# A change to a kernel

A Trainium2 kernel in raw Bass. Each change is traced through the code before it is run; then its result is given, and at the end why.

## The inputs

From the reference program:

~~~python
kernel_name = 'mk_gnn_resnorm_d4_gnn_r8_1ff638'
~~~

The reference program's inputs, by name, type and shape:

~~~text
x: float32 [6250, 256]
src: int32 [100000]
dst: int32 [100000]
L0_gnn_W1: float32 [256, 256]
L0_gnn_att_src1: float32 [4, 64]
L0_gnn_att_dst1: float32 [4, 64]
L0_gnn_b1: float32 [256]
L0_gnn_W2: float32 [256, 64]
L0_gnn_att_src2: float32 [1, 64]
L0_gnn_att_dst2: float32 [1, 64]
L0_gnn_b2: float32 [64]
L0_gnn_Wf: float32 [64, 256]
L0_gnn_bf: float32 [256]
L1_gnn_W1: float32 [256, 128]
L1_gnn_a1: float32 [1, 256]
L1_gnn_W2: float32 [256, 128]
L1_gnn_a2: float32 [1, 256]
L2_gnn_Wq: float32 [256, 256]
L2_gnn_bq: float32 [256]
L2_gnn_Wk: float32 [256, 256]
L2_gnn_bk: float32 [256]
L2_gnn_Wv: float32 [256, 256]
L2_gnn_bv: float32 [256]
L2_gnn_Wo: float32 [256, 256]
L2_gnn_bo: float32 [256]
L3_gnn_W1: float32 [256, 128]
L3_gnn_b1: float32 [128]
L3_gnn_g1: float32 [128]
L3_gnn_be1: float32 [128]
L3_gnn_W2: float32 [128, 64]
L3_gnn_b2: float32 [64]
L3_gnn_g2: float32 [64]
L3_gnn_be2: float32 [64]
L3_gnn_Wfc: float32 [448, 256]
L3_gnn_bfc: float32 [256]
~~~

## The kernel

This version passes the check below. Parts that the changes do not touch are left out, as marked.

~~~python
import concourse.bass as bass
from concourse import mybir
from concourse.alu_op_type import AluOpType as ALU
from contextlib import ExitStack
F32 = mybir.dt.float32
BF16 = mybir.dt.bfloat16
I32 = mybir.dt.int32
ACT = mybir.ActivationFunctionType
AX = mybir.AxisListType
P = 128
N = 6250
E = 100000
D = 256
WIN = -(-N // P)
NW = WIN + 1
# ... lines 16 to 18 left out
UN = 8
# ... lines 20 to 30 left out
class Group:
# ... lines 32 to 34 left out
    def plus(self, n):
        return self.i * UN + (self.k + n)
    def slot(self, n):
        return self.k % n
    def turn(self, n):
        return self.i * (UN // n) + self.k // n
    def exists(self):
        return not isinstance(self.i, int) or 0 <= self.i * UN + self.k < NG
def wait(eng, sem, count):
    if isinstance(count, int) and count <= 0:
        return
    eng.wait_ge(sem, count)
class Link:
    def __init__(self, eng, sem):
        self.eng, self.sem, self.n = eng, sem, 0
# ... lines 50 to 53 left out
def apart(eng, sem, count, passed):
    wait(eng, sem, count)
    eng.sem_inc(passed, 1)
def bc(ap, shape):
    return ap.to_broadcast(shape)
class Memory:
# ... lines 60 to 67 left out
    def sb(self, name, shape, dt=F32):
        return self.stack.enter_context(self.nc.sbuf_tensor(f"{self.stage}_{name}", shape, dt))
    def ps(self, name, shape, dt=F32):
        return self.stack.enter_context(self.nc.psum_tensor(f"{self.stage}_{name}", shape, dt))
    def sem(self, name):
        sem = self.nc.alloc_semaphore(f"{self.stage}_{name}")
        self.sems.append(sem)
        return sem
def constants(nc, m, c):
    c.ident = m.sb("ident", [P, P])
    c.ident16 = m.sb("ident16", [P, P], BF16)
# ... lines 79 to 87 left out
    with nc.Block() as block:
        @block.gpsimd
        def _(pool):
# ... lines 91 to 94 left out
            link(pool.tensor_copy(c.ident16[:, :], c.ident[:, :]))
            for h in range(4):
                link(pool.tensor_scalar(c.big16[:, h, :], c.ident[:, :], BIG, None, ALU.mult))
# ... lines 98 to 107 left out
def sort_edges(nc, c, stage, key_d, other_d, records_d, keep, keys_d=None):
    with ExitStack() as stack:
# ... lines 110 to 129 left out
        ps = m.ps("sums", [P, 2, 256])
        s_in, s_fill, s_back = m.sem("in"), m.sem("fill"), m.sem("back")
        s_pool, s_dve, s_total, s_summed = m.sem("pool"), m.sem("dve"), m.sem("total"), m.sem("summed")
        s_staged, s_scattered = m.sem("staged"), [m.sem(f"scattered{h}") for h in range(2)]
        s_keys = m.sem("keys")
        s_loop, s_base, s_passed = m.sem("loop"), m.sem("base"), m.sem("passed")
        TURNS = EC // (2 * SB)
        A, B = 5, 2
        with nc.Block() as block:
# ... lines 139 to 152 left out
            def _(pool):
# ... lines 154 to 157 left out
                with pool.Fori(0, TURNS) as i:
                    for h in range(2):
                        apart(pool, s_staged, i * 2 + (h + 1), s_passed)
# ... lines 161 to 171 left out
            def _(dve):
# ... lines 173 to 177 left out
                with dve.Fori(0, WIN) as w:
# ... lines 179 to 181 left out
                    dve.tensor_tensor_scan(run[:, :], hit[:, :], bc(c.zero[0:EP, :], [EP, EC]), 0.0, ALU.add, ALU.add).then_inc(s_loop, 1)
                    dve.wait_ge(s_loop, w * A + 2)
                    dve.tensor_copy(total[0:EP, bass.ds(w, 1)], run[:, EC - 1:EC]).then_inc(s_loop, 1)
                    dve.tensor_tensor(hit[:, :], hit[:, :], run[:, :], ALU.mult).then_inc(s_loop, 1)
                    dve.wait_ge(s_loop, w * A + 4)
                    dve.tensor_tensor(rank[:, :], rank[:, :], hit[:, :], ALU.add).then_inc(s_loop, 1)
# ... lines 188 to 190 left out
                link(dve.tensor_scalar(groups[:, :], ps[:, 1, 0:WIN], float(GE - 1), None, ALU.add))
# ... lines 192 to 194 left out
                link(dve.tensor_tensor_scan(ends[:, :], groups[:, :], bc(c.zero[:, :], [P, WIN]), 0.0, ALU.add, ALU.add))
                link(dve.tensor_tensor(offset[:, :], ends[:, :], groups[:, :], ALU.subtract))
                link(dve.tensor_scalar(offset[:, :], offset[:, :], float(GE), -1.0, ALU.mult, ALU.add))
                link(dve.tensor_tensor(offset[0:EP, :], offset[0:EP, :], ps[0:EP, 0, 0:WIN], ALU.add))
                with dve.Fori(0, WIN) as w:
                    dve.tensor_scalar(hit[:, :], winf[:, :], c.lane[0:EP, bass.ds(w, 1)], offset[0:EP, bass.ds(w, 1)],
                                      ALU.is_equal, ALU.mult).then_inc(s_base, 1)
                    dve.wait_ge(s_base, w * B + 1)
                    dve.tensor_tensor(rank[:, :], rank[:, :], hit[:, :], ALU.add).then_inc(s_base, 1)
# ... lines 204 to 207 left out
                link(dve.scalar_tensor_tensor(hit[:, :], run[:, :], -float(P), rank[:, :], ALU.mult, ALU.add))
                link(dve.scalar_tensor_tensor(hit[:, :], hit[:, :], float(NSLOT), run[:, :], ALU.mult, ALU.add))
# ... lines 210 to 218 left out
                for w in range(WIN):
                    link(dve.scalar_tensor_tensor(windowf[:, :], number[:, :], ends[:, w:w + 1], windowf[:, :], ALU.is_ge, ALU.add))
# ... lines 221 to 227 left out
                if keys_d is not None:
                    link(dve.tensor_scalar(keyed[:, :], back[:, :, 1], 0.0, float(PAD_ROW + 1), ALU.is_lt, ALU.mult))
                    dve.tensor_tensor(keyed[:, :], keyed[:, :], back[:, :, 1], ALU.add).then_inc(s_keys, 1)
# ... lines 231 to 233 left out
                link(dve.scalar_tensor_tensor(
                    keep.place[:, :].rearrange("p (g j) -> p g j", j=2), bc(windowf[:, :].rearrange("p (g j) -> p g j", j=1), [P, NG, 2]),
                    -float(P), keep.place[:, :].rearrange("p (g j) -> p g j", j=2), ALU.mult, ALU.add))
def linear(nc, c, stage, sources, weights, bias, width, drain_v, drain_a, tables=(), table_by=""):
    with ExitStack() as stack:
        m = Memory(nc, stack, stage)
        K = len(sources)
        turned = m.sb("turned", [P, 2, K, P])
# ... lines 242 to 246 left out
        s_fetched, s_t, s_turned, s_product, s_v, s_a, s_passed = (m.sem(x) for x in ("fetched", "t", "turned", "product", "v", "a", "passed"))
        s_stored = [m.sem(f"stored{b}") for b in range(2)]
        cuts = [(a, min(a + 512, width)) for a in range(0, width, 512)]
        with nc.Block() as block:
            @block.tensor
            def _(pe):
                def turn(w, b):
                    wait(pe, s_turned, w - 1)
                    apart(pe, s_fetched, w + 1, s_passed)
                    for k, (x, c0, n) in enumerate(sources):
                        last = pe.transpose(ps_t[b][0:n, k * P:(k + 1) * P], fetched[:, b, k, 0:n], c.ident[:, :])
                    last.then_inc(s_t, 1)
                def product(w, b):
                    pe.wait_ge(s_turned, w + 1)
                    if drain_v is not None:
                        wait(pe, s_v, w - 1)
                    if drain_a is not None:
                        wait(pe, s_a, w - 1)
                    for a0, a1 in cuts:
                        for k, (x, c0, n) in enumerate(sources):
                            last = pe.matmul(ps_o[b][:, a0:a1], turned[0:n, b, k, :], weights[k][0:n, a0:a1],
                                             start=k == 0, stop=k == K - 1 and bias is None)
                        if bias is not None:
                            last = pe.matmul(ps_o[b][:, a0:a1], c.ones[0:1, :], bias[0:1, a0:a1], start=False, stop=True)
                    last.then_inc(s_product, 1)
                turn(0, 0)
                turn(1, 1)
                product(0, 0)
                turn(2, 0)
                product(1, 1)
                with pe.Fori(1, NW // 2 - 1) as i:
                    turn(i * 2 + 1, 1)
                    product(i * 2, 0)
                    turn(i * 2 + 2, 0)
                    product(i * 2 + 1, 1)
                turn(NW - 1, 1)
                product(NW - 2, 0)
                product(NW - 1, 1)
            @block.scalar
            def _(act):
                def copy(w, b):
                    act.wait_ge(s_t, w + 1)
                    wait(act, s_product, w - 1)
                    for k, (x, c0, n) in enumerate(sources):
                        last = act.activation(turned[0:n, b, k, :], ps_t[b][0:n, k * P:(k + 1) * P], ACT.Copy)
                    last.then_inc(s_turned, 1)
                def drain(w, b):
# ... lines 294 to 296 left out
                    if "a" in table_by:
                        wait(act, s_stored[b], (w // 2) * (16 * len(tables)) if isinstance(w, int) else (w - b) * (8 * len(tables)))
                    drain_a(act, ps_o[b], w, tile[:, b, :]).then_inc(s_a, 1)
                copy(0, 0)
                copy(1, 1)
                drain(0, 0)
                copy(2, 0)
                drain(1, 1)
                with act.Fori(1, NW // 2 - 1) as i:
                    copy(i * 2 + 1, 1)
                    drain(i * 2, 0)
                    copy(i * 2 + 2, 0)
                    drain(i * 2 + 1, 1)
                copy(NW - 1, 1)
# ... lines 311 to 313 left out
            def _(dve):
                def drain(w, b):
# ... lines 316 to 318 left out
                    if "v" in table_by:
                        wait(dve, s_stored[b], (w // 2) * (16 * len(tables)) if isinstance(w, int) else (w - b) * (8 * len(tables)))
                    drain_v(dve, ps_o[b], w, tile[:, b, :]).then_inc(s_v, 1)
                def fetch(w, b):
                    wait(dve, s_t, w - 1)
                    for k, (x, c0, n) in enumerate(sources):
                        last = dve.tensor_copy(fetched[:, b, k, 0:n], x[:, bass.ds(w, 1), c0:c0 + n].rearrange("p a n -> p (a n)"))
                    last.then_inc(s_fetched, 1)
                fetch(0, 0)
                fetch(1, 1)
                fetch(2, 0)
                drain(0, 0)
                fetch(3, 1)
                drain(1, 1)
                with dve.Fori(1, NW // 2 - 1) as i:
                    fetch(i * 2 + 2, 0)
                    drain(i * 2, 0)
                    fetch(i * 2 + 3, 1)
                    drain(i * 2 + 1, 1)
                drain(NW - 2, 0)
                drain(NW - 1, 1)
            if tables:
                @block.sync
                def _(sp):
                    def store(w, b):
                        if "v" in table_by:
                            sp.wait_ge(s_v, w + 1)
                        if "a" in table_by:
                            sp.wait_ge(s_a, w + 1)
                        for table, c0, n in tables:
                            rows = table.rearrange("(w p) n -> w p n", p=P)
                            sp.dma_start(rows[bass.ds(w, 1), :, :].rearrange("w p n -> (w p) n"), tile[:, b, c0:c0 + n]).then_inc(s_stored[b], 16)
                    with sp.Fori(0, NW // 2) as i:
                        store(i * 2, 0)
                        store(i * 2 + 1, 1)
                    for b in range(2):
                        sp.wait_ge(s_stored[b], 16 * len(tables) * (NW // 2))
class EdgeSemaphores:
    def __init__(self, m):
        self.keys = m.sem("keys")
        self.index = m.sem("index")
        self.onehot = m.sem("onehot")
        self.transposed = m.sem("transposed")
        self.turned = m.sem("turned")
        self.at_node = m.sem("at_node")
        self.added_up = m.sem("added_up")
        self.product = m.sem("product")
        self.logit = m.sem("logit")
# ... lines 367 to 372 stand in the diff
        self.kept = m.sem("kept")
        self.fade = m.sem("fade")
        self.at_peak = m.sem("at_peak")
# ... lines 376 to 381 stand in the diff
        self.ready = m.sem("ready")
        self.passed = m.sem("passed")
        self.distance = m.sem("distance")
        self.passed_dve = m.sem("passed_dve")
def edge_pass(nc, c, stage, order, table, width, acc, R, kind, H=1, C=0, node=None, value_c0=0, count=False, biggest=None, keys=None, query_table=None, buffer=None):
    with ExitStack() as stack:
        m = Memory(nc, stack, stage)
        GS = 8
        guarded = kind in ("gat", "dot")
        weighted = kind != "sum"
        dot = kind == "dot"
        HC = H * C
        OS = UN if weighted else 4
        index = m.sb("index", [P, GS, 2], I32)
        if dot:
            key = m.sb("key", [P, NSLOT + 2 * UN], I32)
            key_index = m.sb("key_index", [P, GS, 2], I32)
            rows = buffer[:, 0:GS * 2 * width].rearrange("p (g j n) -> p g j n", j=2, n=width)
            query = buffer[:, GS * 2 * width:GS * 2 * (width + HC)].rearrange("p (g j n) -> p g j n", j=2, n=HC)
        else:
            rows = m.sb("rows", [P, GS, 2, width])
        onehot = m.sb("onehot", [P, OS, 2, P])
        if weighted:
# ... lines 405 to 411 stand in the diff
            ps_n = m.ps("ps_n", [P, 2, 256])
        if guarded:
            distance = m.sb("distance", [P, 2, P])
            away = m.sb("away", [P, 4, 2, P], BF16)
            logit16 = m.sb("logit16", [P, 2, 2, H], BF16)
# ... lines 417 to 432 stand in the diff
            most = max(lag for lag, _ in stages)
            def turn(i, k0=0, k1=UN):
                windows = None
                if engine_type is not None:
                    _, windows = nc.values_load_multi_w_load_instructions(
                        order.window[0:1, bass.ds(i * UN, UN + LEAD)], engines=(engine_type,), min_val=0, max_val=NW - 1,
                        skip_runtime_bounds_check_because="a window's number is a count of windows, at most WIN")
                for k in range(k0, k1):
                    for lag, what in stages:
                        g = Group(i, k - lag, windows)
                        if g.exists():
                            what(g)
            turn(0)
            with eng.Fori(1, NG // UN) as i:
                turn(i)
            turn(NG // UN, 0, most)
        with nc.Block() as block:
            if dot:
                @block.sync
                def _(sp):
                    sp.dma_start(key[:, 0:NSLOT], keys).then_inc(s.keys, 16)
# ... lines 454 to 460 stand in the diff
                            pool.indirect_dma_start(
                                out=query[:, g.slot(GS), j, :], out_offset=None, in_=query_table,
                                in_offset=bass.IndirectOffsetOnAxis(ap=key_index[:, g.slot(GS), j:j + 1], axis=0),
                            ).then_inc(s_rows[g.slot(GS)], 16)
                        pool.indirect_dma_start(
# ... lines 466 to 472 stand in the diff
                    pe.wait_ge(s.onehot, g.plus(1))
                    wait(pe, s.turned, g.plus(0))
                    for j in range(2):
                        last = pe.transpose(ps_t[:, j, 0:P], onehot[:, g.slot(OS), j, :], c.ident[:, :])
                    last.then_inc(s.transposed, 1)
                def of_node(g):
                    pe.wait_ge(s.turned, g.plus(1))
                    wait(pe, s.added_up, g.plus(0))
                    for j in range(2):
                        last = pe.matmul(ps_n[:, j, 0:3 * H], turned[:, g.slot(4), j, :],
                                         node[:, bass.ds(g.window, 1), 0:3 * H].rearrange("p a n -> p (a n)"), start=True, stop=True)
                    last.then_inc(s.at_node, 1)
# ... lines 485 to 494 stand in the diff
                    wait(pe, s.argument, g.plus(0))
                    for j in range(2):
                        last = pe.matmul(ps_e[:, j, 0:H], turned[:, g.slot(4), j, :], peak16[:, g.slot(4), :], start=True, stop=True)
# ... lines 498 to 511 stand in the diff
                elif guarded:
                    steps(pe, [(1, transpose), (4, of_peak), (3, spread), (2, of_node), (5, sum_edges)], mybir.EngineType.PE)
                elif weighted:
                    steps(pe, [(1, transpose), (2, of_node), (4, sum_edges)], mybir.EngineType.PE)
                else:
                    steps(pe, [(0, sum_edges)])
            @block.scalar
            def _(act):
                def mark(g):
                    wait(act, s.onehot, g.plus(0))
                    for j in range(2):
                        act.activation(distance[:, j, :], c.lane[:, :], ACT.Abs, scale=-1.0,
                                       bias=order.place[:, bass.ds(g.plus(0) * 2 + j, 1)]).then_inc(s.distance, 1)
                    wait(act, s.summed, g.plus(1 - OS))
                    act.wait_ge(s.distance, g.plus(1) * 2)
                    act.activation(onehot[:, g.slot(OS), :, :], distance[:, :, :], ACT.Relu, scale=-1.0, bias=1.0).then_inc(s.onehot, 1)
                def weight(g):
                    w = summand[:, g.slot(2), :, 0:H * (C + 1)].rearrange("p j (h c) -> p j h c", h=H)[:, :, :, C]
                    wait(act, s.summed, g.plus(-1))
                    if guarded:
                        act.wait_ge(s.argument, g.plus(1))
                        act.activation(w, argument[:, g.slot(2), :, :], ACT.Exp).then_inc(s.weight, 1)
# ... lines 534 to 542 stand in the diff
                    wait(act, s.at_peak if guarded else s.at_node, g.plus(-3))
                    if guarded:
                        wait(act, s.peak, g.plus(-3))
# ... lines 546 to 552 stand in the diff
            def _(dve):
                def stage_index(g):
                    if dot:
                        dve.tensor_copy(key_index[:, g.slot(GS), :], key[:, bass.ds(g.plus(GS) * 2, 2)])
                    dve.tensor_copy(index[:, g.slot(GS), :], order.row[:, bass.ds(g.plus(GS) * 2, 2)]).then_inc(s.index, 1)
                def mark(g):
                    wait(dve, s.summed, g.plus(1 - OS))
                    dve.tensor_tensor(onehot[:, g.slot(OS), :, :], bc(c.lane[:, :].rearrange("p (j n) -> p j n", j=1), [P, 2, P]),
                                      bc(order.place[:, bass.ds(g.plus(0) * 2, 2)].rearrange("p (j n) -> p j n", n=1), [P, 2, P]),
                                      ALU.is_equal).then_inc(s.onehot, 1)
                def logits(g):
                    arrived(dve, g)
# ... lines 565 to 580 stand in the diff
                def maximum(g):
                    now = biggest[:, bass.ds(g.window, 1), 0:H].rearrange("p a h -> p (a h)")
                    wait(dve, s.kept, g.plus(0))
# ... lines 584 to 590 stand in the diff
                    last.then_inc(s.peak, 1)
                    dve.wait_ge(s.peak, g.plus(1))
                    dve.tensor_scalar(peak16[:, g.slot(4), :], peak[:, g.slot(4), :], 1.0, None, ALU.mult).then_inc(s.peak16, 1)
                    dve.tensor_tensor(drop[:, g.slot(2), :], before[:, g.slot(2), :], peak[:, g.slot(4), :], ALU.subtract).then_inc(s.drop, 1)
                    dve.tensor_scalar(now, peak[:, g.slot(4), :], 1.0, None, ALU.mult).then_inc(s.kept, 1)
                def subtract(g):
# ... lines 597 to 617 stand in the diff
                    dve.wait_ge(s.keys, 16)
                    dve.memset(key[:, NSLOT:], PAD_ROW).then_inc(s.ready, 1)
                    for k in range(GS):
                        dve.tensor_copy(key_index[:, k, :], key[:, 2 * k:2 * k + 2])
                for k in range(GS):
                    dve.tensor_copy(index[:, k, :], order.row[:, 2 * k:2 * k + 2]).then_inc(s.index, 1)
                if count:
                    dve.memset(summand[:, :, :, R - 1:R], 1.0).then_inc(s.ready, 1)
                    dve.wait_ge(s.ready, 1)
# ... lines 627 to 633 stand in the diff
    return x[:, 0:NW * n].rearrange("p (w n) -> p w n", n=n)
def keep_valid(link, dve, c, x):
    n = x.shape[2]
    link(dve.tensor_tensor(x[:, LAST:NW, :], x[:, LAST:NW, :], bc(c.valid[:, :].rearrange("p (w n) -> p w n", n=1), [P, 2, n]), ALU.mult))
def normalize(link, dve, c, x, scratch, small):
    mean, var = small[:, 0, :], small[:, 1, :]
    def wide(a):
        return bc(a.rearrange("p (w n) -> p w n", n=1), [P, NW, D])
    link(dve.tensor_reduce(mean, x, AX.X, ALU.add))
    link(dve.tensor_scalar(mean, mean, 1.0 / D, None, ALU.mult))
    link(dve.tensor_tensor(x, x, wide(mean), ALU.subtract))
    link(dve.tensor_tensor(scratch, x, x, ALU.mult))
    link(dve.tensor_reduce(var, scratch, AX.X, ALU.add))
    link.asked(dve.tensor_scalar(var, var, 1.0 / D, EPS, ALU.mult, ALU.add))
    link(dve.tensor_tensor(x, x, wide(var), ALU.mult))
    keep_valid(link, dve, c, x)
def inverse_root(pool, minus_half, x):
    return pool.tensor_tensor(x, x, bc(minus_half, [P, x.shape[1]]), ALU.pow)
def on_vector(nc, c, stage, loads, work, root=None):
    with ExitStack() as stack:
        m = Memory(nc, stack, stage)
        s_loaded, s_step, s_ask, s_root = (m.sem(x) for x in ("loaded", "step", "ask", "root"))
        with nc.Block() as block:
            if root is not None:
                @block.gpsimd
                def _(pool):
                    pool.wait_ge(s_ask, 1)
                    inverse_root(pool, c.minus_half[:, :], root).then_inc(s_root, 1)
            @block.sync
            def _(sp):
                for to, frm in loads:
                    sp.dma_start(to, frm).then_inc(s_loaded, 16)
            @block.vector
            def _(dve):
                if loads:
                    dve.wait_ge(s_loaded, 16 * len(loads))
                link = Link(dve, s_step)
                def asked(ins):
                    ins.then_inc(s_ask, 1)
# ... lines 673 to 679 left out
def fold(link, dve, w, c0, a, H, C, to, scratch):
    n = H * C
    for k in range(2):
        link(dve.tensor_tensor(scratch[:, 0:n], w[:, k, c0:c0 + n], a, ALU.mult))
        link(dve.tensor_reduce(w[:, k, to:to + H], scratch[:, 0:n].rearrange("p (h c) -> p h c", h=H), AX.X, ALU.add))
# ... lines 685 to 688 left out
def gnn_kernel(nc, x, src, dst,
# ... lines 690 to 693 left out
    records = [nc.dram_tensor(f"records_{n}", [P, NSLOT, 2], I32, kind="Internal").ap() for n in ("dst", "src")]
    tables = {n: nc.dram_tensor(f"table_{n}", [NPAD, n], F32, kind="Internal").ap() for n in (264, 66, 258, 256, 512, 128, 64)}
    def drain(eng, to, frm, scale=1.0):
        if eng is nc.vector or not hasattr(eng, "activation"):
            return eng.tensor_copy(to, frm)
        return eng.activation(to, frm, ACT.Copy, scale=scale)
    with ExitStack() as stack:
# ... lines 701 to 707 left out
        kept = {n: (nc.dram_tensor(f"kept_row_{n}", [P, NSLOT + 2 * UN], I32, kind="Internal").ap(),
                    nc.dram_tensor(f"kept_place_{n}", [P, NSLOT], F32, kind="Internal").ap(),
                    nc.dram_tensor(f"kept_window_{n}", [P, WT], I32, kind="Internal").ap()) for n in ("dst", "src")}
        def move_order(name, load):
            s_moved = m.sem(f"moved_{name}_{load}")
            with nc.Block() as block:
                @block.sync
                def _(sp):
                    for d, t in zip(kept[name], (order.row, order.place, order.window)):
                        to, frm = (t[:, :], d) if load else (d, t[:, :])
                        sp.dma_start(to, frm).then_inc(s_moved, 16)
                    sp.wait_ge(s_moved, 48)
        keys = nc.dram_tensor("keys", [P, NSLOT], I32, kind="Internal").ap()
# ... lines 721 to 725 left out
        X = m.sb("X", [P, NW * D])
# ... lines 727 to 734 left out
        x3, y3 = all_windows(X), all_windows(Y)
        def wide(a, *shape):
            return bc(a, [P, NW, *shape])
        def at(t, w, n, c0=0, c1=None):
            return t[:, bass.ds(w * n + c0, (n if c1 is None else c1) - c0)]
        with ExitStack() as st:
# ... lines 741 to 750 left out
            on_vector(nc, c, "a1w", [
                (x3[:, 0:LAST, :], x[0:LAST * P, :].rearrange("(w p) n -> p w n", p=P)),
                (X[0:VALID, LAST * D:(LAST + 1) * D], x[LAST * P:N, :]),
# ... lines 754 to 757 left out
            R = 4 * 65 + 1
            def drain_v(dve, ps, w, tile):
                dve.tensor_copy(at(acc, w, R, 0, 260).rearrange("p (h c) -> p h c", h=4)[:, :, 0:64], ps[:, 0:256].rearrange("p (h c) -> p h c", h=4))
                return dve.tensor_copy(nodes[:, bass.ds(w, 1), :].rearrange("p a n -> p (a n)"), ps[:, 256:264])
            def drain_a(act, ps, w, tile):
                return act.activation(tile[:, 0:264], ps[:, 0:264], ACT.Copy)
            linear(nc, c, "a1l", [(x3, 0, P), (x3, P, P)], [W[:, 0, :], W[:, 1, :]], None, 264, drain_v, drain_a, [(tables[264], 0, 264)], "a")
        def split_nodes(link, dve, c0, H):
            rest = nodes[:, :, c0:c0 + H]
            for k in range(3):
                part = node_parts[:, :, k * H:(k + 1) * H]
                link(dve.tensor_scalar(part, rest, 1.0, None, ALU.mult))
                if k < 2:
                    link(dve.tensor_tensor(rest, rest, part, ALU.subtract))
        def self_loops(tag, H, C, R, ones):
            with ExitStack() as st:
# ... lines 774 to 776 left out
                a = acc[:, 0:NW * R].rearrange("p (w r) -> p w r", r=R)
                with nc.Block() as block:
# ... lines 779 to 783 left out
                    def _(dve):
                        link = Link(dve, s_step)
                        link(dve.tensor_tensor(own, nodes[:, :, 0:H], nodes[:, :, H:2 * H], ALU.add))
                        link(dve.scalar_tensor_tensor(own, own, 0.2, own, ALU.mult, ALU.max))
                        link(dve.tensor_scalar(rounded[:, :, 0:H], own, 1.0, None, ALU.mult))
                        link(dve.tensor_scalar(biggest[:, :, 0:H], rounded[:, :, 0:H], 1.0, None, ALU.mult))
                        dve.tensor_tensor(excess, own, biggest[:, :, 0:H], ALU.subtract).then_inc(s_excess, 1)
                        split_nodes(link, dve, H, H)
                        link(dve.memset(a[:, :, 0:H * (C + 1)].rearrange("p w (h c) -> p w h c", h=H)[:, :, :, C], 1.0))
                        if ones:
                            link(dve.memset(a[:, :, R - 1:R], 1.0))
                        dve.wait_ge(s_weights, 1)
                        for h in range(H):
                            part = a[:, :, h * (C + 1):(h + 1) * (C + 1)]
                            link(dve.tensor_tensor(part, part, wide(excess[:, :, h:h + 1], C + 1), ALU.mult))
        self_loops("a1s", 4, 64, R, True)
        edge_pass(nc, c, "a1e", order, tables[264], 264, acc, R, "gat", H=4, C=64, node=node_parts, count=True, biggest=biggest)
        with ExitStack() as st:
# ... lines 802 to 806 left out
            def work(link, dve):
                a = acc[:, 0:NW * R].rearrange("p (w r) -> p w r", r=R)
                link(dve.tensor_copy(degree[:, :], a[:, :, R - 1]))
                for h in range(4):
                    z = a[:, :, h * 65 + 64:h * 65 + 65]
                    link(dve.reciprocal(z, z))
                    link(dve.tensor_tensor(y3[:, :, h * 64:(h + 1) * 64], a[:, :, h * 65:h * 65 + 64], wide(z, 64), ALU.mult))
                link(dve.tensor_tensor(y3, y3, bc(bias[:, :].rearrange("p (w n) -> p w n", w=1), [P, NW, 256]), ALU.add))
# ... lines 815 to 822 left out
            def drain_v2(dve, ps, w, tile):
                dve.tensor_copy(at(acc, w, 65, 0, 64), ps[:, 0:64])
                return dve.tensor_copy(nodes[:, bass.ds(w, 1), 0:2].rearrange("p a n -> p (a n)"), ps[:, 64:66])
            def drain_a2(act, ps, w, tile):
                return act.activation(tile[:, 0:66], ps[:, 0:66], ACT.Copy)
            linear(nc, c, "a2l", [(y3, 0, P), (y3, P, P)], [W[:, 0, :], W[:, 1, :]], None, 66, drain_v2, drain_a2, [(tables[66], 0, 66)], "a")
        self_loops("a2s", 1, 64, 65, False)
        edge_pass(nc, c, "a2e", order, tables[66], 66, acc, 65, "gat", H=1, C=64, node=node_parts, biggest=biggest)
        def add_to_x(dve, ps, w, tile):
            return dve.tensor_tensor(at(X, w, D), at(X, w, D), ps[:, 0:D], ALU.add)
        with ExitStack() as st:
# ... lines 834 to 838 left out
            def work(link, dve):
                a = acc[:, 0:NW * 65].rearrange("p (w r) -> p w r", r=65)
                link(dve.reciprocal(a[:, :, 64:65], a[:, :, 64:65]))
                link(dve.tensor_tensor(h64, a[:, :, 0:64], wide(a[:, :, 64:65], 64), ALU.mult))
                link(dve.tensor_tensor(h64, h64, bc(bias[:, :].rearrange("p (w n) -> p w n", w=1), [P, NW, 64]), ALU.add))
            on_vector(nc, c, "afw", [(W[0:64, :], a_wf), (brow[:, :], row(a_bf)), (bias[:, :], spread_row(a_b2, 64))], work)
            linear(nc, c, "afl", [(h64, 0, 64)], [W], brow, 256, add_to_x, None)
        with ExitStack() as st:
# ... lines 847 to 850 left out
            R = 2 * 129
            def work(link, dve):
# ... lines 853 to 856 left out
                link(dve.memset(acc[:, 0:NW * R], 0.0))
                for h in range(2):
                    z = acc[:, 0:NW * R].rearrange("p (w r) -> p w r", r=R)[:, LAST:NW, h * 129 + 128]
                    link(dve.tensor_scalar(z, c.valid[:, :], -1.0, 1.0, ALU.mult, ALU.add))
# ... lines 861 to 866 left out
            def drain_ab(act, ps, w, tile):
                return act.activation(tile[:, 0:258], ps[:, 0:258], ACT.Copy)
# ... lines 869 to 871 left out
        edge_pass(nc, c, "be", order, tables[258], 258, acc, R, "neg", H=2, C=128, node=node_parts)
        with ExitStack() as st:
# ... lines 874 to 876 left out
            def work(link, dve):
                a = acc[:, 0:NW * R].rearrange("p (w r) -> p w r", r=R)
                for h in range(2):
                    z = a[:, :, h * 129 + 128:h * 129 + 129]
                    link(dve.reciprocal(z, z))
                    link(dve.tensor_tensor(y3[:, :, h * 128:(h + 1) * 128], a[:, :, h * 129:h * 129 + 128], wide(z, 128), ALU.mult))
# ... lines 883 to 893 left out
            def work(link, dve):
                low = acc[:, 0:NW * D].rearrange("p (w n) -> p w n", n=D)
                link(dve.scalar_tensor_tensor(y3, y3, 0.0, low, ALU.max, ALU.add))
                link(dve.scalar_tensor_tensor(x3, y3, -1.0, x3, ALU.add, ALU.add))
# ... lines 898 to 901 left out
            def drain_at(act, ps, w, tile):
                act.activation(tile[:, 0:256], ps[:, 0:256], ACT.Copy, scale=32.0 ** -0.5)
                return act.activation(tile[:, 256:768], ps[:, 256:768], ACT.Copy)
# ... lines 905 to 912 left out
        R = 8 * 33
        edge_pass(nc, c, "te", order, tables[512], 512, acc, R, "dot", H=8, C=32, value_c0=256, biggest=biggest,
                  keys=keys, query_table=tables[256], buffer=Y)
        with ExitStack() as st:
            mm = Memory(nc, st, "to")
            W = mm.sb("W", [P, 2, 256])
            brow = mm.sb("brow", [1, 256])
            def work(link, dve):
                a = acc[:, 0:NW * R].rearrange("p (w r) -> p w r", r=R)
                for h in range(8):
# ... lines 923 to 925 left out
                    link(dve.tensor_tensor(y3[:, :, h * 32:(h + 1) * 32], a[:, :, h * 33:h * 33 + 32], wide(z, 32), ALU.mult))
# ... lines 927 to 932 left out
        def dinv(n):
            return bc(small[:, 1, :].rearrange("p (w n) -> p w n", n=1), [P, NW, n])
        def convolve(tag, sources, weights, n):
            def drain_v(dve, ps, w, tile):
                dve.tensor_tensor(tile[:, 0:n], ps[:, 0:n], bc(small[:, 1, bass.ds(w, 1)], [P, n]), ALU.mult)
                return dve.tensor_tensor(at(acc, w, n), ps[:, 0:n], bc(small[:, 1, bass.ds(w, 1)], [P, n]), ALU.mult)
            linear(nc, c, tag + "l", sources, weights, None, n, drain_v, None, [(tables[n], 0, n)], "v")
            edge_pass(nc, c, tag + "e", order, tables[n], n, acc, n, "sum")
        def batch_norm(tag, n, to, b, gamma, beta):
            with ExitStack() as st:
# ... lines 943 to 946 left out
                scale = mm.sb("scale", [P, n])
                ps = mm.ps("ps", [P, 2, 512])
                s_loaded, s_step, s_part, s_sum, s_ask, s_root = (mm.sem(x) for x in ("loaded", "step", "part", "sum", "ask", "root"))
# ... lines 950 to 952 left out
                def rows(v):
                    return bc(v.rearrange("p (w n) -> p w n", w=1), [P, NW, n])
                with nc.Block() as block:
# ... lines 956 to 960 left out
                    def _(pool):
                        pool.wait_ge(s_ask, 1)
                        inverse_root(pool, c.minus_half[:, :], scale[:, :]).then_inc(s_root, 1)
# ... lines 964 to 969 left out
                    def _(dve):
                        link = Link(dve, s_step)
                        dve.wait_ge(s_loaded, 48)
                        link(dve.tensor_tensor(a, a, dinv(n), ALU.mult))
                        link(dve.tensor_tensor(a, a, rows(vecs[:, 0, :]), ALU.add))
                        keep_valid(link, dve, c, a)
                        dve.tensor_reduce(part[:, :], down, AX.X, ALU.add).then_inc(s_part, 1)
                        dve.wait_ge(s_sum, 1)
                        link(dve.tensor_scalar(mean[:, :], ps[:, 0, 0:n], 1.0 / N, None, ALU.mult))
                        link(dve.tensor_tensor(a, a, rows(mean[:, :]), ALU.subtract))
                        keep_valid(link, dve, c, a)
                        link(dve.tensor_tensor(to, a, a, ALU.mult))
                        dve.tensor_reduce(part[:, :], to.rearrange("p w n -> p n w"), AX.X, ALU.add).then_inc(s_part, 1)
                        dve.wait_ge(s_sum, 2)
                        dve.tensor_scalar(scale[:, :], ps[:, 1, 0:n], 1.0 / N, EPS, ALU.mult, ALU.add).then_inc(s_ask, 1)
                        dve.wait_ge(s_root, 1)
                        link(dve.tensor_tensor(scale[:, :], scale[:, :], vecs[:, 1, :], ALU.mult))
                        link(dve.tensor_tensor(a, a, rows(scale[:, :]), ALU.mult))
                        link(dve.tensor_tensor(a, a, rows(vecs[:, 2, :]), ALU.add))
                        link(dve.tensor_scalar(to, a, 0.0, None, ALU.max))
# ... lines 990 to 1006 left out
        with ExitStack() as st:
# ... lines 1008 to 1012 left out
            def drain_vf(dve, ps, w, tile):
                return dve.scalar_tensor_tensor(at(X, w, D), ps[:, 0:D], 0.0, at(X, w, D), ALU.max, ALU.add)
            linear(nc, c, "gfl", [(x3, 0, P), (x3, P, P), (f1w, 0, P), (f2w, 0, 64)], [W[:, k, :] for k in range(4)], brow, 256, drain_vf, None)
            on_vector(nc, c, "last", [], lambda link, dve: normalize(link, dve, c, x3, y3, small), small[:, 1, :])
        s_out = m.sem("out")
        with nc.Block() as block:
            @block.sync
            def _(sp):
                sp.dma_start(out[0:LAST * P, :].rearrange("(w p) n -> p w n", p=P), x3[:, 0:LAST, :]).then_inc(s_out, 16)
                sp.dma_start(out[LAST * P:N, :], X[0:VALID, LAST * D:(LAST + 1) * D]).then_inc(s_out, 16)
# ... lines 1023 to 1028 left out
def kernel(**inputs):
# ... lines 1030 to 1034 left out
    for name in _INS:
        a = np.ascontiguousarray(inputs[name])
        arrays[f"in_{name}"] = a
        args.append(nc.dram_tensor(f"in_{name}", a.shape, mybir.dt.from_np(a.dtype), kind="ExternalInput").ap())
    out = nc.dram_tensor("out", (N, D), F32, kind="ExternalOutput").ap()
# ... lines 1040 to 1042 left out
~~~

## The check

Each version is built for the chip and then run in the instruction-level simulator with its race detector on. The run must end, and the outputs must be finite and agree with the reference within bounds. A version can fail by a data race, a semaphore race, a deadlock, NaN or inf, wrong values, a read of memory that it has not written, or a refusal by the build. The simulator fills memory that was never written with NaN and refuses most reads of bytes that still belong to an earlier tile. The race detector takes semaphore waits and drains, with what follows from them, as order. Queue order serves between TensorE's matmuls and transposes, except in the row-tile case below; on another engine it does not order a compute instruction's write after an earlier compute instruction's read, whatever the distance. It also counts as data races, when nothing orders them, two engines on one PSUM bank and 32-partition quadrant, reads included; two matmuls from different row tiles of one tiling mode into one bank and quadrant; and two Pool instructions in which different Q7 cores both read or both write the same 16 partitions, the cores being counted from each operand's start partition. A wait on an engine's compute instruction covers its earlier compute instructions. Most reads of SBUF or PSUM bytes last written under another tensor's name are refused, padding included.

## Change 1, to the kernel above

~~~diff
--- before.py
+++ after.py
@@ -367,6 +367,7 @@
         self.logit16 = m.sem("logit16")
         self.spread = m.sem("spread")
         self.before = m.sem("before")
+        self.highest = m.sem("highest")
         self.peak = m.sem("peak")
         self.peak16 = m.sem("peak16")
         self.drop = m.sem("drop")
@@ -376,6 +377,7 @@
         self.argument = m.sem("argument")
         self.weight = m.sem("weight")
         self.summand = m.sem("summand")
+        self.summand_act = m.sem("summand_act")
         self.summed = m.sem("summed")
         self.faded = m.sem("faded")
         self.added = m.sem("added")
@@ -405,7 +407,7 @@
             turned = m.sb("turned", [P, 4, 2, P], BF16)
             logit = m.sb("logit", [P, 4, 2, H])
             summand = m.sb("summand", [P, 2, 2, R])
-            product = m.sb("product", [P, 2, HC if dot else H])
+            product = m.sb("product", [P, 4, 2, HC if dot else H])
             ps_t = m.ps("ps_t", [P, 2, 256])
         if weighted and not dot:
             added_up = m.sb("added_up", [P, 2, H])
@@ -417,16 +419,19 @@
             before = m.sb("before", [P, 2, H])
             peak = m.sb("peak", [P, 4, H])
             peak16 = m.sb("peak16", [P, 4, H], BF16)
+            highest = m.sb("highest", [P, H])
             drop = m.sb("drop", [P, 2, H])
             fade = m.sb("fade", [P, 4, H])
             argument = m.sb("argument", [P, 2, 2, H])
             ps_m = m.ps("ps_m", [P, max(H, 2), 2, P])
             ps_e = m.ps("ps_e", [P, 2, 256])
-        ps_u = m.ps("ps_u", [P, 512])
+        ps_u = m.ps("ps_u", [P, 2, 512])
         s = EdgeSemaphores(m)
         s_rows = [m.sem(f"rows{g}") for g in range(GS)]
         per_group = 64 if dot else 32
-        freed = s.summand if weighted else s.summed
+        by_act = {"gat": 2, "dot": 1, "neg": 0, "sum": 0}[kind]
+        weighed = [s.summand] * (by_act < 2) + [s.summand_act] * (by_act > 0)
+        freed = weighed if weighted else [s.summed]
         def arrived(eng, g):
             eng.wait_ge(s_rows[g.slot(GS)], g.turn(GS) * per_group + per_group)
         def steps(eng, stages, engine_type=None):
@@ -454,7 +459,9 @@
             @block.gpsimd
             def _(pool):
                 def gather(g):
-                    wait(pool, freed, g.plus(1 - GS))
+                    for sem in freed:
+                        if not (isinstance(g.i, int) and g.plus(1 - GS) <= 0):
+                            apart(pool, sem, g.plus(1 - GS), s.passed)
                     apart(pool, s.index, g.plus(1), s.passed)
                     for j in range(2):
                         if dot:
@@ -466,7 +473,12 @@
                             out=rows[:, g.slot(GS), j, :], out_offset=None, in_=table,
                             in_offset=bass.IndirectOffsetOnAxis(ap=index[:, g.slot(GS), j:j + 1], axis=0),
                         ).then_inc(s_rows[g.slot(GS)], 16)
-                steps(pool, [(0, gather)])
+                def multiply(g):
+                    if not (isinstance(g.i, int) and g.plus(-3) <= 0):
+                        apart(pool, s.logit, g.plus(-3), s.passed)
+                    apart(pool, s_rows[g.slot(GS)], g.turn(GS) * per_group + per_group, s.passed)
+                    pool.tensor_tensor(product[:, g.slot(4), :, :], query[:, g.slot(GS), :, :], rows[:, g.slot(GS), :, 0:HC], ALU.mult).then_inc(s.product, 1)
+                steps(pool, [(0, gather), (3, multiply)] if dot else [(0, gather)])
             @block.tensor
             def _(pe):
                 def transpose(g):
@@ -485,10 +497,14 @@
                 def spread(g):
                     pe.wait_ge(s.logit16, g.plus(1))
                     wait(pe, s.peak, g.plus(0))
+                    if dot:
+                        pe.wait_ge(s.turned, g.plus(1))
                     for h in range(H):
+                        if dot:
+                            pe.matmul(ps_m[:, h, :, :], c.ident16[:, :], away[:, g.slot(4), :, :], start=True, stop=False)
                         for j in range(2):
                             last = pe.matmul(ps_m[:, h, j, :], bc(logit16[:, g.slot(2), j, h:h + 1], [P, P]), c.ident16[:, :],
-                                             start=True, stop=True)
+                                             start=not dot, stop=True)
                     last.then_inc(s.spread, 1)
                 def of_peak(g):
                     pe.wait_ge(s.peak16, g.plus(1))
@@ -498,14 +514,15 @@
                     last.then_inc(s.at_peak, 1)
                 def sum_edges(g):
                     if weighted:
-                        pe.wait_ge(s.summand, g.plus(1))
+                        for sem in weighed:
+                            pe.wait_ge(sem, g.plus(1))
                     else:
                         pe.wait_ge(s.onehot, g.plus(1))
                         arrived(pe, g)
-                    wait(pe, s.added, g.plus(0))
+                    wait(pe, s.added, g.plus(-1))
                     for j in range(2):
                         rhs = summand[:, g.slot(2), j, :] if weighted else rows[:, g.slot(GS), j, 0:R]
-                        last = pe.matmul(ps_u[:, 0:R], onehot[:, g.slot(OS), j, :], rhs, start=j == 0, stop=j == 1)
+                        last = pe.matmul(ps_u[:, g.slot(2), 0:R], onehot[:, g.slot(OS), j, :], rhs, start=j == 0, stop=j == 1)
                     last.then_inc(s.summed, 1)
                 if dot:
                     steps(pe, [(1, transpose), (4, of_peak), (3, spread), (5, sum_edges)])
@@ -534,9 +551,18 @@
                     else:
                         act.wait_ge(s.logit, g.plus(1))
                         act.activation(w, logit[:, g.slot(4), :, :], ACT.Exp, scale=-1.0).then_inc(s.weight, 1)
+                def weigh(g):
+                    act.wait_ge(s.weight, g.plus(1))
+                    arrived(act, g)
+                    for j in range(by_act):
+                        for h in range(H):
+                            at = h * (C + 1)
+                            last = act.activation(summand[:, g.slot(2), j, at:at + C], rows[:, g.slot(GS), j, value_c0 + h * C:value_c0 + (h + 1) * C],
+                                                  ACT.Copy, scale=summand[:, g.slot(2), j, at + C:at + C + 1])
+                    last.then_inc(s.summand_act, 1)
                 def fading(g):
                     act.wait_ge(s.drop, g.plus(1))
-                    wait(act, s.faded, g.plus(-3))
+                    wait(act, s.added, g.plus(-3))
                     act.activation(fade[:, g.slot(4), :], drop[:, g.slot(2), :], ACT.Exp).then_inc(s.fade, 1)
                 def copy(g):
                     act.wait_ge(s.transposed, g.plus(1))
@@ -546,7 +572,7 @@
                         act.activation(away[:, g.slot(4), :, :], ps_t[:, :, 0:P], ACT.Copy, scale=BIG, bias=-BIG)
                     act.activation(turned[:, g.slot(4), :, :], ps_t[:, :, 0:P], ACT.Copy).then_inc(s.turned, 1)
                 if guarded:
-                    steps(act, [(1, copy), (0, mark), (4, fading), (4, weight)])
+                    steps(act, [(1, copy), (0, mark), (4, fading), (5, weigh), (4, weight)])
                 elif weighted:
                     steps(act, [(1, copy), (3, weight)])
             @block.vector
@@ -565,16 +591,15 @@
                     stage_index(g)
                     to = logit[:, g.slot(4), :, :]
                     if dot:
-                        dve.tensor_tensor(product[:, :, :], query[:, g.slot(GS), :, :], rows[:, g.slot(GS), :, 0:HC], ALU.mult).then_inc(s.product, 1)
                         dve.wait_ge(s.product, g.plus(1))
-                        dve.tensor_reduce(to, product[:, :, :].rearrange("p j (h c) -> p j h c", h=H), AX.X, ALU.add).then_inc(s.logit, 1)
+                        dve.tensor_reduce(to, product[:, g.slot(4), :, :].rearrange("p j (h c) -> p j h c", h=H), AX.X, ALU.add).then_inc(s.logit, 1)
                     else:
                         dve.wait_ge(s.at_node, g.plus(1))
                         dve.tensor_reduce(added_up[:, :, :], ps_n[:, :, 0:3 * H].rearrange("p j (k h) -> p j h k", k=3), AX.X, ALU.add).then_inc(s.added_up, 1)
                         dve.wait_ge(s.added_up, g.plus(1))
-                        dve.tensor_tensor(product[:, :, :], added_up[:, :, :], rows[:, g.slot(GS), :, HC:HC + H], ALU.add).then_inc(s.product, 1)
+                        dve.tensor_tensor(product[:, g.slot(4), :, :], added_up[:, :, :], rows[:, g.slot(GS), :, HC:HC + H], ALU.add).then_inc(s.product, 1)
                         dve.wait_ge(s.product, g.plus(1))
-                        dve.scalar_tensor_tensor(to, product[:, :, :], 0.2, product[:, :, :], ALU.mult, ALU.max).then_inc(s.logit, 1)
+                        dve.scalar_tensor_tensor(to, product[:, g.slot(4), :, :], 0.2, product[:, g.slot(4), :, :], ALU.mult, ALU.max).then_inc(s.logit, 1)
                     if guarded:
                         dve.wait_ge(s.logit, g.plus(1))
                         dve.tensor_scalar(logit16[:, g.slot(2), :, :], to, CLIP, -CLIP, ALU.min, ALU.max).then_inc(s.logit16, 1)
@@ -584,7 +609,11 @@
                     dve.tensor_scalar(before[:, g.slot(2), :], now, 1.0, None, ALU.mult).then_inc(s.before, 1)
                     apart(dve, s.before, g.plus(1), s.passed_dve)
                     apart(dve, s.spread, g.plus(1), s.passed_dve)
-                    for h in range(H):
+                    if dot:
+                        dve.tensor_reduce(highest[:, :], ps_m[:, :, :, :].rearrange("p h j e -> p h (j e)"), AX.X, ALU.max).then_inc(s.highest, 1)
+                        dve.wait_ge(s.highest, g.plus(1))
+                        last = dve.tensor_tensor(peak[:, g.slot(4), :], highest[:, :], before[:, g.slot(2), :], ALU.max)
+                    for h in range(0 if dot else H):
                         last = dve.tensor_tensor_reduce(out=ps_m[:, h, :, :], in0=ps_m[:, h, :, :], in1=away[:, g.slot(4), :, :], scale=1.0,
                                                         scalar=before[:, g.slot(2), h:h + 1], op0=ALU.add, op1=ALU.max,
                                                         accum_out=peak[:, g.slot(4), h:h + 1])
@@ -597,21 +626,29 @@
                     dve.wait_ge(s.at_peak, g.plus(1))
                     dve.tensor_tensor(argument[:, g.slot(2), :, :], logit[:, g.slot(4), :, :], ps_e[:, :, 0:H], ALU.subtract).then_inc(s.argument, 1)
                 def weigh(g):
+                    if by_act == 2:
+                        return
                     dve.wait_ge(s.weight, g.plus(1))
                     out = summand[:, g.slot(2), :, 0:H * (C + 1)].rearrange("p j (h c) -> p j h c", h=H)
-                    dve.tensor_tensor(out[:, :, :, 0:C], rows[:, g.slot(GS), :, value_c0:value_c0 + HC].rearrange("p j (h c) -> p j h c", h=H),
-                                      bc(out[:, :, :, C:C + 1], [P, 2, H, C]), ALU.mult).then_inc(s.summand, 1)
+                    dve.tensor_tensor(out[:, by_act:, :, 0:C],
+                                      rows[:, g.slot(GS), by_act:, value_c0:value_c0 + HC].rearrange("p j (h c) -> p j h c", h=H),
+                                      bc(out[:, by_act:, :, C:C + 1], [P, 2 - by_act, H, C]), ALU.mult).then_inc(s.summand, 1)
                 def add(g):
                     wait(dve, s.added, g.plus(0))
                     at = g.window * R
                     mine = acc[:, bass.ds(at, R)]
+                    if guarded and R == C + 1:
+                        dve.wait_ge(s.summed, g.plus(1))
+                        apart(dve, s.fade, g.plus(1), s.passed_dve)
+                        dve.scalar_tensor_tensor(mine, mine, fade[:, g.slot(4), 0:1], ps_u[:, g.slot(2), 0:R], ALU.mult, ALU.add).then_inc(s.added, 1)
+                        return
                     if guarded:
                         dve.wait_ge(s.fade, g.plus(1))
                         part = acc[:, bass.ds(at, H * (C + 1))].rearrange("p (h c) -> p h c", h=H)
                         dve.tensor_tensor(part, part, bc(fade[:, g.slot(4), :].rearrange("p (h c) -> p h c", c=1), [P, H, C + 1]), ALU.mult).then_inc(s.faded, 1)
                         dve.wait_ge(s.faded, g.plus(1))
                     dve.wait_ge(s.summed, g.plus(1))
-                    dve.tensor_tensor(mine, mine, ps_u[:, 0:R], ALU.add).then_inc(s.added, 1)
+                    dve.tensor_tensor(mine, mine, ps_u[:, g.slot(2), 0:R], ALU.add).then_inc(s.added, 1)
                     if not weighted:
                         stage_index(g)
                 if dot:
@@ -627,7 +664,7 @@
                 if guarded:
                     steps(dve, [(4, maximum), (3, logits), (6, add), (4, subtract), (5, weigh)], mybir.EngineType.DVE)
                 elif weighted:
-                    steps(dve, [(0, mark), (3, logits), (5, add), (4, weigh)], mybir.EngineType.DVE)
+                    steps(dve, [(4, weigh), (0, mark), (3, logits), (5, add)], mybir.EngineType.DVE)
                 else:
                     steps(dve, [(0, mark), (2, add)], mybir.EngineType.DVE)
 def all_windows(x, n=D):
~~~

### Trace

1. The hunks in order.
- New semaphores `highest` and `summand_act`.
- `product` gains a 4-slot axis. SBUF `highest` is [P,H]. `ps_u` becomes two banks.
- `by_act` is 2 for gat, 1 for dot, 0 for neg and sum. `weighed` and `freed` become lists.
- Pool: `gather` waits per semaphore in `freed`, and `multiply` at lag 3 for dot.
- PE: `spread` seeds `ps_m` with `away` for dot. `sum_edges` waits on each of `weighed`, uses `added` one group looser, and picks a `ps_u` slot.
- ACT: new `weigh` at lag 5, placed before `weight`. `fading` waits on `added`.
- DVE: product slots, a reduce for the dot maximum, `weigh` returning at once for gat, a fused `add` for R == C+1, and a new stage order for neg.

2. PSUM space. Dot has `ps_t` 1 bank, `ps_m` 8·2·128·4 = 8 KiB or 4 banks, `ps_e` 1 and `ps_u` 2, so 8 of 8. Gat with H=4 has 1+1+2+1+2 = 7. Both fit. `product` for dot grows from 2 KiB to 8 KiB; the SBUF total cannot be formed because many allocations are left out.

3. Does the seeded `spread` accumulate properly? `ps_m[:, h]` is 256 fp32, so two heads share a bank. For each h the seed has `start=True` over both j, setting those columns' bits, and on the chip the two j matmuls with `start=False` add to them. The next head's start clears the bank's bits, but the previous head is already complete, and the Trainium skill's PSUM page says only bits are cleared, not data. Values are identity times `away` plus the spread logit, which is the old sum. `pe.wait_ge(s.turned, g.plus(1))` covers the earlier `away` activation. Rewriting `away` for g waits on `s.peak` ≥ g-3, hence after spread(g-4). On the chip the values hold, and the waits hold.

4. Dot maximum. `highest` [P,8] comes from a reduce over (j e), then a max with `before`. Its rewrite at g follows `wait(dve, s.kept, g.plus(0))`, which covers the previous read. `s.highest` orders the read after the write. Only one operand is in PSUM.

5. Pool `multiply`. Group g writes product slot g%4 once `s.logit` ≥ g-3, so the reduce of g-4 is done. For g=4 that is 1; for g ≤ 3 the wait is skipped. Inputs are SBUF and fp32, legal on Pool. The DVE waits `s.product` ≥ g+1. Could Pool block? At step 8, gather(8) needs index 9, from logits(0), whose product was multiplied at Pool step 3. No cycle.

6. `ps_u`. sum_edges(g) waits added ≥ g-1, so group g-2, the same slot's last reader, is done. g=2 needs added ≥ 1. The other slot lies in another bank, so PE and DVE do not collide.

7. `rows` in gat are freed by `summand_act` alone. ACT weigh(g) follows `s.weight`, which follows `s.argument` from the DVE after logits(g). DVE reads are covered. The count column memset is covered through the same path.

8. `fade`: fading(g) waits added ≥ g-3, so add(g-4), the slot's last reader, is done, in the fused form as well.

9. The removed DVE wait in gat. `if by_act == 2: return` drops `dve.wait_ge(s.weight, g.plus(1))`. What did that wait order? ACT ran fading then weight, so weight(g) covered fading(g)'s read of `drop[:, g.slot(2)]`. Old DVE step g+3 ran weigh(g-2) before maximum(g) in step g+4 wrote the same drop slot. Is there another path now?
DVE step g+4 begins with maximum(g); add(g-2), which waits `s.fade`, comes later in that step. So the path can go through spread(g).

10. Middle trip, g=10: fading(8) is at ACT step 12, followed there by weigh(7). PE sum_edges(7) at step 12 waits `summand_act` ≥ 8, which covers fading(8). spread(10) is at PE step 13, and maximum(10) waits for it. Ordered. Within the Fori all groups exist, so this persists.

11. First trip, g=2: drop slot 0, written by group 0 and read by fading(0) at ACT step 4. ACT step 4 is copy(3), mark(4), fading(0), then weight(0); weigh(-1) does not exist, so neither does sum_edges(-1) at PE step 4. maximum(2) is at DVE step 6. Its waits before the drop write are `s.kept` ≥ 2, `s.before` ≥ 3, `s.spread` ≥ 3 and `s.peak` ≥ 3. PE before spread(2) in step 5 has:
- transpose(4): onehot ≥ 5, met by mark(4), and turned ≥ 4, met by copy(3). Both precede fading(0).
- of_peak(1): peak16 ≥ 2 and argument ≥ 1, both DVE.
- spread(2) itself: logit16 ≥ 3 and peak ≥ 2, both DVE.
sum_edges(0), the first to wait on ACT's weigh(0), comes after spread(2) in step 5.

12. DVE steps 4 and 5 themselves: logits(2) waits rows and at_node ≥ 3, and of_node(2) needs turned ≥ 3, that is copy(2). subtract(1) waits at_peak ≥ 2, reached through transpose(4) again. add(-1) does not exist, and weigh(0) returns. The gathers for these groups carry no ACT wait. So nothing orders fading(0)'s read of drop slot 0 before `dve.tensor_tensor(drop[:, g.slot(2), :], ...)` of group 2. Group 3 is covered again: sum_edges(0) at PE step 5 waits weigh(0), after fading(1), and precedes spread(3).

13. The neighbouring buffer `argument`: subtract(2) in step 6 follows add(0), which waits `s.summed` ≥ 1, hence summand_act ≥ 1, hence weight(0). That closes even at the start. In dot, by_act is 1 and DVE weigh(0) still waits `s.weight` ≥ 1, so drop is safe there.

14. Neg reorder: weigh(k-4) moves ahead of mark(k). ACT weight(k-4) needs only logit(k-4) from the previous step and an earlier summed, so it does not block. summand slot reuse is held by weight's wait on `s.summed`.

15. Weighing up. Arithmetic, space in PSUM and liveness look sound. The one fault found is in the first gat pass: ACT's read of drop slot 0 for group 0 against the DVE's write for group 2, unordered on every schedule though probably benign in time. The race detector should report it; the forecast is a data race.

Verdict before the run: it fails with a data race (chance of passing: 13 in 100).

### Result

The version failed with a data race.

~~~text
RaceCondition: Single-core race (core 0)
WRITE(a1e_drop) without proper synchronization with prior op READ(a1e_drop) which is Activation instruction #175, but this WRITE is only synchronized with Activation instructions through #174.
Prior Instruction I-2151 : ACT Activation wait:S[a1e_drop]>=1 out=[dt.float32@a1e_fade_set:[[16, 128], [1, 4]]] in=[dt.float32@a1e_drop_set:[[8, 128], [1, 4]], 0, 1, 0] func=ActivationFunctionType.Exp  update:S[a1e_fade]++1
Current Instruction I-2802 : DVE TensorTensor out=[dt.float32@a1e_drop_set:[[8, 128], [1, 4]]] in=[dt.float32@a1e_before_set:[[8, 128], [1, 4]], dt.float32@a1e_peak_set+8:[[16, 128], [1, 4]]] op=AluOpType.subtract  update:S[a1e_drop]++1
~~~

## Why change 1 failed

Another version passed the same check. Against the failing version:

~~~diff
--- before.py
+++ after.py
@@ -504,7 +504,7 @@
                             pe.matmul(ps_m[:, h, :, :], c.ident16[:, :], away[:, g.slot(4), :, :], start=True, stop=False)
                         for j in range(2):
                             last = pe.matmul(ps_m[:, h, j, :], bc(logit16[:, g.slot(2), j, h:h + 1], [P, P]), c.ident16[:, :],
-                                             start=not dot, stop=True)
+                                             start=not dot, stop=not dot or j == 1)
                     last.then_inc(s.spread, 1)
                 def of_peak(g):
                     pe.wait_ge(s.peak16, g.plus(1))
@@ -620,6 +620,7 @@
                     last.then_inc(s.peak, 1)
                     dve.wait_ge(s.peak, g.plus(1))
                     dve.tensor_scalar(peak16[:, g.slot(4), :], peak[:, g.slot(4), :], 1.0, None, ALU.mult).then_inc(s.peak16, 1)
+                    wait(dve, s.fade, g.plus(-1))
                     dve.tensor_tensor(drop[:, g.slot(2), :], before[:, g.slot(2), :], peak[:, g.slot(4), :], ALU.subtract).then_inc(s.drop, 1)
                     dve.tensor_scalar(now, peak[:, g.slot(4), :], 1.0, None, ALU.mult).then_inc(s.kept, 1)
                 def subtract(g):
~~~

The message names `a1e_drop`. ACT I-2151 waits for `a1e_drop` ≥ 1, so it is `fading(0)` reading slot 0. DVE I-2802 reads `peak` at +8, slot 2 of width H = 4, so it is the `drop` write of `maximum(2)`, also to slot 0.

For gat, the change makes DVE `weigh` return under `if by_act == 2`, which drops `dve.wait_ge(s.weight, g.plus(1))`. In the passing kernel, `weigh(0)` ran that wait before `maximum(2)`, and ACT's `weight(0)` follows `fading(0)`.

The new path goes through `summand_act` and `sum_edges`, but `sum_edges(0)` stands after `spread(2)` on PE. Before `spread(2)`, PE waits on ACT only up to `mark(4)`, issued just before `fading(0)`. The message's pair #174 and #175 fits this; that #174 is the last activation of `mark(4)` is likely.

The rule comes from the check: a read and a later write on different engines need semaphore order. The repair's `wait(dve, s.fade, g.plus(-1))` asks for `fade` ≥ 1 at g = 2, which only `fading(0)` gives. That cures the race.

The Trainium skill's architecture page calls unsynchronised access by independent engines a real hazard. Whether a chip would ever run DVE that far ahead is not run and unclear, since `fading(0)` is ready right behind `mark(4)`.

The trace in hindsight. The forecast was right. Step 9 asked what the removed `s.weight` wait had ordered, step 10 showed the steady state is covered, and steps 11 and 12 found the uncovered pair, `fading(0)` against `maximum(2)`, exactly the message's pair.

Step 15 is too narrow in "The one fault found is in the first gat pass": `a2e` is also "gat" with `by_act` 2 and the same stage lists, and its fused `add(0)` likewise comes after `maximum(2)`, so it likely has the same gap (not run; the check stopped at `a1e`). The added wait covers it too.

The other version's pass settles in the simulator the doubts closed in steps 3 to 8, 13 and 14, except that it also altered the `stop` flag of the seeded `spread`, which step 3 never examined, and that its added `s.fade` wait runs in dot too, so the pass does not test step 13's path for `drop` in dot alone.

To carry over. When a change moves work to another engine and a function now returns early, list every read that its dropped wait also covered, and trace the replacement path for the first groups, where lagged stages do not yet exist, as well as for a middle trip.
